# A change to a kernel

A Trainium2 kernel in Tile for eight cores. Each change is traced through the code before it is run; then its result is given, and at the end why.

## The inputs

From the reference program:

~~~python
kernel_name = 'mk_flamingo_gated_d1_seqx_r2_40905b'
~~~

The reference program's inputs, by name, type and shape, before any split over the cores:

~~~text
x: bfloat16 [4, 2048, 512]
ctx_1024: bfloat16 [4, 154, 512]
g_xattn: bfloat16 [1]
g_ffn: bfloat16 [1]
L0_xattn_Wq: bfloat16 [512, 512]
L0_xattn_Wk: bfloat16 [512, 512]
L0_xattn_Wv: bfloat16 [512, 512]
L0_xattn_Wo: bfloat16 [512, 512]
L0_ffn_W_r: bfloat16 [512, 512]
L0_ffn_W_k: bfloat16 [512, 512]
L0_ffn_W_v: bfloat16 [512, 512]
L0_ffn_mu_r: bfloat16 [512]
L0_ffn_mu_k: bfloat16 [512]
~~~

## The kernel

This version passes the check below.

~~~python
import concourse.bass as bass
import concourse.masks as masks
from concourse import mybir
from concourse.libnrt import ArmIdentity
from concourse.kernels.custom_comms.operand import get_peer_info
F = mybir.ActivationFunctionType
A = mybir.AluOpType
BF = mybir.dt.bfloat16
F32 = mybir.dt.float32
POOL = mybir.EngineType.Pool
SP = mybir.EngineType.SP
T = 1024
D = 512
CTX = 154
REM = CTX - 128
H = 16
SCALE = 32 ** -0.5
GROUPS = [[5], [6, 7], [0, 1], [2, 3], [4]]
LIMIT = 75.0
ALL = [list(range(8))]
def input_shard_spec():
    return {
        "x": (("core_a", "core_b"), "hbm", None),
        "ctx_1024": (("core_a", "core_b"), None, None),
    }
def kernel(tc, ins, outs):
    nc = tc.nc
    out = outs[0][:, :, :].rearrange("b (h i p) d -> p (b h) i d", h=2, p=128)
    with (
        tc.sbuf_pool(name="const", bufs=1) as cp,
        tc.sbuf_pool(name="work", bufs=2) as wp,
        tc.psum_pool(name="psA", bufs=2) as pa,
        tc.psum_pool(name="psB", bufs=4) as pb,
    ):
        ctx_a = cp.tile([128, D], BF, name="ctx_a")
        ctx_b = cp.tile([REM, D], BF, name="ctx_b")
        x = cp.tile([128, 8, D], BF, name="x")
        xin = ins["x"][0, :, :].rearrange("(i p) d -> p i d", p=128)
        def wt_load(key, name):
            w = cp.tile([128, 4, D], BF, name=name)
            nc.sync.dma_start_transpose(out=w[:], in_=ins[key][:, :])
            return w
        nc.scalar.dma_start(out=x[:, 4:6, :], in_=xin[:, 4:6, :])
        nc.sync.dma_start(out=ctx_a[:], in_=ins["ctx_1024"][0, 0:128, :])
        nc.sync.dma_start(out=ctx_b[:], in_=ins["ctx_1024"][0, 128:CTX, :])
        nc.scalar.dma_start(out=x[:, 6:8, :], in_=xin[:, 6:8, :])
        wk_t = wt_load("L0_xattn_Wk", "wk_t")
        wq_t = wt_load("L0_xattn_Wq", "wq_t")
        wv_t = wt_load("L0_xattn_Wv", "wv_t")
        nc.scalar.dma_start(out=x[:, 0:4, :], in_=xin[:, 0:4, :])
        wo_t = wt_load("L0_xattn_Wo", "wo_t")
        fr_t = wt_load("L0_ffn_W_r", "fr_t")
        fk_t = wt_load("L0_ffn_W_k", "fk_t")
        fv_t = wt_load("L0_ffn_W_v", "fv_t")
        mu_b = cp.tile([128, 2, 4], BF, name="mu_b")
        g_b = cp.tile([128, 2], BF, name="g_b")
        with nc.allow_non_contiguous_dma(reason="small vectors"):
            nc.gpsimd.dma_start(out=mu_b[:, 0, :], in_=ins["L0_ffn_mu_r"][:].rearrange("(a p) -> p a", p=128))
            nc.gpsimd.dma_start(out=mu_b[:, 1, :], in_=ins["L0_ffn_mu_k"][:].rearrange("(a p) -> p a", p=128))
            nc.gpsimd.dma_start(out=g_b[:, 0:1], in_=ins["g_xattn"][:].unsqueeze(0).to_broadcast([128, 1]))
            nc.gpsimd.dma_start(out=g_b[:, 1:2], in_=ins["g_ffn"][:].unsqueeze(0).to_broadcast([128, 1]))
        ident = cp.tile([128, 128], BF, name="ident")
        masks.make_identity(nc, ident[:])
        mhalf = cp.tile([128, 2], F32, name="mhalf")
        nc.vector.memset(mhalf[:], -0.5)
        mu = cp.tile([128, 2, 4], F32, name="mu")
        nc.vector.tensor_copy(mu[:], mu_b[:])
        tg = cp.tile([128, 2], F32, name="tg")
        nc.scalar.activation(tg[:], g_b[:], F.Tanh)
        tgh = cp.tile([128, 1], F32, name="tgh")
        nc.vector.tensor_scalar(tgh[:], tg[:, 1:2], 0.5, None, op0=A.mult)
        ctx_t = cp.tile([128, 4, CTX], BF, name="ctx_t")
        ctx_r = cp.tile([128, 4, 128], BF, name="ctx_r")
        nc.gpsimd.memset(ctx_r[:], 0.0)
        pt = pb.tile([128, 4, 128], BF, name="tr", tag="B")
        for c in range(4):
            nc.tensor.transpose(pt[:, c, :], ctx_a[:, c * 128 : c * 128 + 128], ident[:])
        nc.vector.tensor_copy(ctx_t[:, :, 0:128], pt[:])
        pt = pb.tile([128, 4, 32], BF, name="tr", tag="B")
        for c in range(4):
            nc.tensor.transpose(pt[:, c, 0:REM], ctx_b[:, c * 128 : c * 128 + 128], ident[0:REM, 0:REM])
        nc.vector.tensor_copy(ctx_t[:, :, 128:CTX], pt[:, :, 0:REM])
        nc.vector.tensor_copy(
            ctx_r[:].rearrange("p a (i k) -> p a i k", i=4)[:, :, :, 0:REM],
            pt[:, :, 0:REM].unsqueeze(2).to_broadcast([128, 4, 4, REM]),
        )
        kz = cp.tile([128, H, 128], BF, name="kz")
        kb = cp.tile([128, 4, 128], BF, name="kb")
        nc.gpsimd.memset(kz[:], 0.0)
        nc.gpsimd.memset(kb[:], 0.0)
        kzv = kz[:].rearrange("p (g i) k -> p g i k", i=4)
        kp = pa.tile([128, 4, 256], F32, name="kp", tag="A")
        for g in range(4):
            for c in range(4):
                nc.tensor.matmul(kp[:, g, 0:CTX], lhsT=wk_t[:, c, g * 128 : g * 128 + 128], rhs=ctx_t[:, c, :], start=(c == 0), stop=(c == 3))
        for i in range(4):
            s = slice(32 * i, 32 * i + 32)
            if i < 2:
                nc.vector.tensor_copy(kzv[s, :, i, :], kp[s, :, 0:128])
            else:
                nc.scalar.copy(kzv[s, :, i, :], kp[s, :, 0:128])
            nc.scalar.copy(kb[s, :, 32 * i : 32 * i + REM], kp[s, :, 128:CTX])
        def score_bound():
            gp = pb.tile([128, 4, 128], F32, name="gp", tag="B")
            for g in range(4):
                for c in range(4):
                    w = wq_t[:, c, g * 128 : g * 128 + 128]
                    nc.tensor.matmul(gp[:, g, :], lhsT=w, rhs=w, start=(c == 0), stop=(c == 3))
            gram = cp.tile([128, 4, 128], BF, name="gram")
            nc.scalar.copy(gram[:], gp[:])
            kn = pb.tile([128, 20], F32, name="kn", tag="B")
            for g in range(4):
                u = pb.tile([128, 4, 128], F32, name="u", tag="B")
                nc.tensor.matmul(u[:], lhsT=gram[:, g, :], rhs=kz[:, 4 * g : 4 * g + 4, :], start=True, stop=True)
                p = wp.tile([128, 4, 128], BF, name="gk")
                nc.vector.tensor_tensor(p[:], u[:], kz[:, 4 * g : 4 * g + 4, :], op=A.mult)
                for i in range(4):
                    nc.tensor.matmul(kn[:, 4 * g + i : 4 * g + i + 1], lhsT=p[:, i, :], rhs=ones[:, 0:1], start=True, stop=True)
            u = pb.tile([128, 4, 128], F32, name="u", tag="B")
            for g in range(4):
                nc.tensor.matmul(u[:, g, :], lhsT=gram[:, g, :], rhs=kb[:, g, :], start=True, stop=True)
            p = wp.tile([128, 4, 128], BF, name="gk")
            nc.vector.tensor_tensor(p[:], u[:], kb[:], op=A.mult)
            for g in range(4):
                nc.tensor.matmul(kn[:, 16 + g : 17 + g], lhsT=p[:, g, :], rhs=ones[:, 0:1], start=True, stop=True)
            top = cp.tile([128, 1], F32, name="top")
            nc.vector.reduce_max(top[:], kn[:], axis=mybir.AxisListType.X)
            bad = cp.tile([128, 1], BF, name="bad")
            nc.vector.tensor_scalar(bad[:], top[:], LIMIT * LIMIT / 16.0, None, op0=A.is_gt)
            cnt = pb.tile([128, 1], F32, name="cnt", tag="B")
            nc.tensor.matmul(cnt[:], lhsT=ones[:], rhs=bad[:], start=True, stop=True)
            nc.vector.tensor_scalar(escale[:], cnt[:], 0.5, SCALE, op0=A.is_lt, op1=A.mult)
        ones = cp.tile([128, 128], BF, name="ones")
        nc.vector.memset(ones[:], 1.0)
        escale = cp.tile([128, 1], F32, name="escale")
        score_bound()
        vm = cp.tile([128, H, 33], BF, name="vm")
        vr = cp.tile([128, 4, 4, 33], BF, name="vr")
        nc.gpsimd.memset(vm[:], 1.0)
        nc.gpsimd.memset(vr[:], 0.0)
        for i in range(4):
            nc.gpsimd.memset(vr[32 * i : 32 * i + REM, :, i, 32:33], 1.0)
        vp = pa.tile([128, 2, D], F32, name="vp", tag="A")
        for c in range(4):
            nc.tensor.matmul(vp[:, 0, :], lhsT=ctx_t[:, c, 0:128], rhs=wv_t[:, c, :], start=(c == 0), stop=(c == 3))
        for c in range(4):
            nc.tensor.matmul(vp[:, 1, :], lhsT=ctx_r[:, c, :], rhs=wv_t[:, c, :], start=(c == 0), stop=(c == 3))
        nc.vector.tensor_scalar(vm[:, :, 0:32], vp[:, 0, :].rearrange("p (h d) -> p h d", h=H), tg[:, 0:1], None, op0=A.mult)
        for i in range(4):
            s = slice(32 * i, 32 * i + REM)
            nc.vector.tensor_scalar(
                vr[s, :, i, 0:32], vp[s, 1, :].rearrange("p (g i d) -> p g i d", g=4, i=4)[:, :, i, :], tg[s, 0:1], None, op0=A.mult)
        stat = cp.tile([128, 2, 8, 6], F32, name="stat")
        mv = cp.tile([128, 2, 8, 2], F32, name="mv")
        ve = cp.tile([128, 2, 8], F32, name="ve")
        rstd = cp.tile([128, 2, 8], F32, name="rstd")
        def ln_stats(w, i, src):
            nc.vector.bn_stats(stat[:, w, i, :], src)
            nc.vector.bn_aggr(mv[:, w, i, :], stat[:, w, i, :])
        def ln_rstd(w, i, n):
            nc.vector.tensor_scalar(ve[:, w, i : i + n], mv[:, w, i : i + n, 1], 1e-5, None, op0=A.add)
            nc.gpsimd.tensor_tensor(rstd[:, w, i : i + n], ve[:, w, i : i + n], mhalf[:, 0:n], op=A.pow)
        def ln_apply(w, i, src, dst):
            nc.vector.tensor_scalar(dst, src, mv[:, w, i, 0:1], rstd[:, w, i : i + 1], op0=A.subtract, op1=A.mult)
        xT = cp.tile([128, 4, T], BF, name="xT")
        qT = cp.tile([128, 4, T], BF, name="qT")
        pm = cp.tile([128, H, T], BF, name="pm")
        pr = cp.tile([128, 4, T], BF, name="pr")
        x2 = x
        nT = cp.tile([128, 4, T + 2], BF, name="nT")
        hs = cp.tile([128, 4], BF, name="hs")
        hr = cp.tile([128, 4], BF, name="hr")
        nc.vector.memset(hr[:], 0.0)
        rx = [cp.tile([128, 7, len(g) * D], BF, name=f"rx{k}") for k, g in enumerate(GROUPS)]
        def ln1(i):
            for k in (i, i + 1):
                ln_stats(0, k, x[:, k, :])
            ln_rstd(0, i, 2)
            for k in (i, i + 1):
                xn = wp.tile([128, D], BF, name="xn")
                ln_apply(0, k, x[:, k, :], xn[:])
                pt = pb.tile([128, 4, 128], BF, name="tr", tag="B")
                for c in range(4):
                    nc.tensor.transpose(pt[:, c, :], xn[:, c * 128 : c * 128 + 128], ident[:])
                nc.scalar.copy(xT[:, :, k * 128 : k * 128 + 128], pt[:])
        def qproj(hf):
            s = slice(hf * 512, hf * 512 + 512)
            for g in range(4):
                ps = pb.tile([128, 512], F32, name="q", tag="B")
                for c in range(4):
                    nc.tensor.matmul(ps[:], lhsT=wq_t[:, c, g * 128 : g * 128 + 128], rhs=xT[:, c, s], start=(c == 0), stop=(c == 3))
                if g % 2:
                    nc.scalar.copy(qT[:, g, s], ps[:])
                else:
                    nc.vector.tensor_copy(qT[:, g, s], ps[:])
        def scores(hf, g):
            s = slice(hf * 512, hf * 512 + 512)
            for j in range(2):
                ps = pa.tile([128, 2, 512], F32, name="s", tag="A")
                for k in range(2):
                    nc.tensor.matmul(ps[:, k, :], lhsT=kz[:, 4 * g + 2 * j + k, :], rhs=qT[:, g, s], start=True, stop=True)
                nc.scalar.activation(pm[:, 4 * g + 2 * j : 4 * g + 2 * j + 2, s], ps[:], F.Exp, scale=escale[:, 0:1])
            if g % 2 == 1:
                ps = pa.tile([128, 2, 512], F32, name="s", tag="A")
                for k in range(2):
                    nc.tensor.matmul(ps[:, k, :], lhsT=kb[:, g - 1 + k, :], rhs=qT[:, g - 1 + k, s], start=True, stop=True)
                nc.scalar.activation(pr[:, g - 1 : g + 1, s], ps[:], F.Exp, scale=escale[:, 0:1])
        def attn_out(i):
            s = slice(i * 128, i * 128 + 128)
            ao = wp.tile([128, D], BF, name="ao")
            for hh in range(2):
                ps = pb.tile([128, 8, 33], F32, name="av", tag="B")
                for k in range(2):
                    nc.tensor.matmul(ps[:, 4 * k : 4 * k + 4, :], lhsT=pr[:, 2 * hh + k, s], rhs=vr[:, 2 * hh + k, :, :], start=(k == 0), stop=False, skip_group_check=True)
                for k in range(8):
                    nc.tensor.matmul(ps[:, k, :], lhsT=pm[:, 8 * hh + k, s], rhs=vm[:, 8 * hh + k, :], start=False, stop=(k == 7), skip_group_check=True)
                rc = wp.tile([128, 8, 1], F32, name="rc")
                nc.vector.reciprocal(rc[:], ps[:, :, 32:33])
                nc.vector.tensor_tensor(
                    ao[:, hh * 256 : hh * 256 + 256].rearrange("p (h d) -> p h d", h=8), ps[:, :, 0:32], rc[:].to_broadcast([128, 8, 32]), op=A.mult)
            pt = pb.tile([128, 4, 128], BF, name="tr", tag="B")
            for c in range(4):
                nc.tensor.transpose(pt[:, c, :], ao[:, c * 128 : c * 128 + 128], ident[:])
            aoT = wp.tile([128, 4, 128], BF, name="aoT")
            nc.scalar.copy(aoT[:], pt[:])
            ps = pb.tile([128, 512], F32, name="o", tag="B")
            for c in range(4):
                nc.tensor.matmul(ps[:], lhsT=aoT[:, c, :], rhs=wo_t[:, c, :], start=(c == 0), stop=(c == 3))
            nc.vector.tensor_tensor(x2[:, i, :], ps[:], x[:, i, :], op=A.add)
            xn = wp.tile([128, D], BF, name="xn2")
            ln_stats(1, i, x2[:, i, :])
            ln_rstd(1, i, 1)
            ln_apply(1, i, x2[:, i, :], xn[:])
            pt = pb.tile([128, 4, 128], BF, name="tr", tag="B")
            for c in range(4):
                nc.tensor.transpose(pt[:, c, :], xn[:, c * 128 : c * 128 + 128], ident[:])
            nc.scalar.copy(nT[:, :, 2 + i * 128 : 2 + i * 128 + 128], pt[:])
        def ffn(k):
            tiles = GROUPS[k]
            n = len(tiles) * 128
            t0 = tiles[0] * 128
            xr = wp.tile([128, 4, 256], BF, name="xr")
            xk = wp.tile([128, 4, 256], BF, name="xk")
            d = wp.tile([128, 4, 256], BF, name="d")
            eng = nc.vector if k == len(GROUPS) - 1 else nc.gpsimd
            eng.tensor_tensor(d[:, :, 0:n], nT[:, :, 2 + t0 : 2 + t0 + n], nT[:, :, 1 + t0 : 1 + t0 + n], op=A.subtract)
            for w, o in ((1, xk), (0, xr)):
                for c in range(4):
                    nc.vector.scalar_tensor_tensor(o[:, c, 0:n], d[:, c, 0:n], mu[:, w, c : c + 1], nT[:, c, 1 + t0 : 1 + t0 + n], op0=A.mult, op1=A.add)
            for j, i in enumerate(tiles):
                s = slice(j * 128, j * 128 + 128)
                ps = pb.tile([128, 4, 128], F32, name="k", tag="B")
                for g in range(4):
                    for c in range(4):
                        nc.tensor.matmul(ps[:, g, :], lhsT=fk_t[:, c, g * 128 : g * 128 + 128], rhs=xk[:, c, s], start=(c == 0), stop=(c == 3))
                rl = wp.tile([128, 4, 128], BF, name="rl")
                nc.scalar.activation(rl[:], ps[:], F.Relu)
                ka = wp.tile([128, 4, 128], BF, name="ka")
                nc.vector.tensor_tensor(ka[:], rl[:], rl[:], op=A.mult)
                ps = pb.tile([128, 512], F32, name="r", tag="B")
                for c in range(4):
                    nc.tensor.matmul(ps[:], lhsT=xr[:, c, s], rhs=fr_t[:, c, :], start=(c == 0), stop=(c == 3))
                th = wp.tile([128, 512], BF, name="th")
                nc.scalar.activation(th[:], ps[:], F.Tanh, scale=0.5)
                ps = pb.tile([128, 512], F32, name="v", tag="B")
                for c in range(4):
                    nc.tensor.matmul(ps[:], lhsT=ka[:, c, :], rhs=fv_t[:, c, :], start=(c == 0), stop=(c == 3))
                u = wp.tile([128, 512], BF, name="u")
                nc.vector.scalar_tensor_tensor(u[:], th[:], 1.0, ps[:], op0=A.add, op1=A.mult)
                nc.vector.tensor_tensor(x2[:, i, :], u[:], x2[:, i, :], op=A.add)
        def send(k, cc, sem):
            for arm in tc.SwitchCoreId([POOL, SP], n=128):
                r = arm.logical % 8
                if r == 0:
                    cc.wait_inc(sem, SEM_TOTAL, acquire=[rx[k][:]])
                    for j, i in enumerate(GROUPS[k]):
                        nc.sync.dma_start(out=out[:, 0, i, :], in_=x2[:, i, :])
                        nc.sync.dma_start(out=out[:, 1:8, i, :], in_=rx[k][:, :, j * D : j * D + D])
                else:
                    to = get_peer_info(arm.pa, ArmIdentity(phys(arm, 0), n=128).pa)
                    cc.remote_dma(rx[k][:, r - 1, :], x2[:, GROUPS[k][0] : GROUPS[k][-1] + 1, :].rearrange("p i d -> p (i d)"), remote_sem=sem, pid=to.peer_pid, routing_id=to.peer_routing_id, dma_engine_mask=to.peer_dma_mask)
        def phys(arm, r):
            want = arm.logical - arm.logical % 8 + r
            return next(k for k in range(128) if ArmIdentity(k, n=128).logical == want)
        def mask_bits(r):
            a = next(ArmIdentity(k, n=128) for k in range(128) if ArmIdentity(k, n=128).logical == r)
            z = ArmIdentity(phys(a, 0), n=128)
            return bin(get_peer_info(a.pa, z.pa).peer_dma_mask).count("1")
        SEM_TOTAL = sum(mask_bits(r) for r in range(1, 8))
        with tc.manual_schedule(engines={POOL}):
            ln1(4)
            ln1(6)
            qproj(1)
            scores(1, 0)
            scores(1, 1)
            ln1(0)
            scores(1, 2)
            scores(1, 3)
            ln1(2)
            qproj(0)
            nc.vector.tensor_scalar(fv_t[:], fv_t[:], tgh[:, 0:1], None, op0=A.mult)
            for g, i in enumerate((7, 4, 5, 6)):
                attn_out(i)
                scores(0, g)
            with tc.collective(replica_groups=ALL, shared_outs=[hr[:], *[t[:] for t in rx]], sems=1 + len(GROUPS)) as cc:
                hsem, *sems = cc.sems
                nc.vector.tensor_copy(hs[:], nT[:, :, T + 1])
                attn_out(0)
                ffn(0)
                attn_out(1)
                ffn(1)
                attn_out(2)
                attn_out(3)
                for arm in tc.SwitchCoreId([POOL], n=128):
                    r = arm.logical % 8
                    if r % 2 == 0:
                        to = get_peer_info(arm.pa, ArmIdentity(phys(arm, r + 1), n=128).pa)
                        cc.remote_dma(hr[:], hs[:], remote_sem=hsem, pid=to.peer_pid, routing_id=to.peer_routing_id, dma_engine_mask=to.peer_dma_mask & -to.peer_dma_mask)
                    else:
                        cc.wait_inc(hsem, 1, acquire=[hr[:]])
                nc.vector.tensor_copy(nT[:, :, 1], hr[:])
                send(0, cc, sems[0])
                send(1, cc, sems[1])
                ffn(2)
                ffn(3)
                send(2, cc, sems[2])
                ffn(4)
                send(3, cc, sems[3])
                send(4, cc, sems[4])
~~~

## The check

Each version is built for the chip and then run in the instruction-level simulator with its race detector on. The run must end, and the outputs must be finite and agree with the reference within bounds. A version can fail by a data race, a semaphore race, a deadlock, NaN or inf, wrong values, a read of memory that it has not written, or a refusal by the build. The simulator fills memory that was never written with NaN and refuses most reads of bytes that still belong to an earlier tile. Tile gives a tile its slot at its first write; tiles of one tag take their slots in the order in which the code first writes them, while other ready work may be reordered; a deadlock over slots is found when the kernel is built.

## Change 1, to the kernel above

~~~diff
--- before.py
+++ after.py
@@ -7,6 +7,9 @@
 A = mybir.AluOpType
 BF = mybir.dt.bfloat16
 F32 = mybir.dt.float32
+PE = mybir.EngineType.PE
+ACT = mybir.EngineType.Activation
+DVE = mybir.EngineType.DVE
 POOL = mybir.EngineType.Pool
 SP = mybir.EngineType.SP
 T = 1024
@@ -30,7 +33,8 @@
         tc.sbuf_pool(name="const", bufs=1) as cp,
         tc.sbuf_pool(name="work", bufs=2) as wp,
         tc.psum_pool(name="psA", bufs=2) as pa,
-        tc.psum_pool(name="psB", bufs=4) as pb,
+        tc.psum_pool(name="psB", bufs=3) as pb,
+        tc.psum_pool(name="psC", bufs=1) as pc,
     ):
         ctx_a = cp.tile([128, D], BF, name="ctx_a")
         ctx_b = cp.tile([REM, D], BF, name="ctx_b")
@@ -55,12 +59,24 @@
         mu_b = cp.tile([128, 2, 4], BF, name="mu_b")
         g_b = cp.tile([128, 2], BF, name="g_b")
         with nc.allow_non_contiguous_dma(reason="small vectors"):
-            nc.gpsimd.dma_start(out=mu_b[:, 0, :], in_=ins["L0_ffn_mu_r"][:].rearrange("(a p) -> p a", p=128))
-            nc.gpsimd.dma_start(out=mu_b[:, 1, :], in_=ins["L0_ffn_mu_k"][:].rearrange("(a p) -> p a", p=128))
-            nc.gpsimd.dma_start(out=g_b[:, 0:1], in_=ins["g_xattn"][:].unsqueeze(0).to_broadcast([128, 1]))
-            nc.gpsimd.dma_start(out=g_b[:, 1:2], in_=ins["g_ffn"][:].unsqueeze(0).to_broadcast([128, 1]))
+            nc.sync.dma_start(out=g_b[:, 0:1], in_=ins["g_xattn"][:].unsqueeze(0).to_broadcast([128, 1]))
+            nc.sync.dma_start(out=g_b[:, 1:2], in_=ins["g_ffn"][:].unsqueeze(0).to_broadcast([128, 1]))
+            nc.sync.dma_start(out=mu_b[:, 0, :], in_=ins["L0_ffn_mu_r"][:].rearrange("(a p) -> p a", p=128))
+            nc.sync.dma_start(out=mu_b[:, 1, :], in_=ins["L0_ffn_mu_k"][:].rearrange("(a p) -> p a", p=128))
         ident = cp.tile([128, 128], BF, name="ident")
         masks.make_identity(nc, ident[:])
+        ctx_r = cp.tile([128, 4, 128], BF, name="ctx_r")
+        kz = cp.tile([128, H, 128], BF, name="kz")
+        kb = cp.tile([128, 4, 128], BF, name="kb")
+        vm = cp.tile([128, H, 33], BF, name="vm")
+        vr = cp.tile([128, 4, 4, 33], BF, name="vr")
+        nc.vector.memset(ctx_r[:], 0.0)
+        nc.gpsimd.memset(kz[:], 0.0)
+        nc.gpsimd.memset(kb[:], 0.0)
+        nc.gpsimd.memset(vm[:, :, 32:33], 1.0)
+        nc.gpsimd.memset(vr[:], 0.0)
+        for i in range(4):
+            nc.gpsimd.memset(vr[32 * i : 32 * i + REM, :, i, 32:33], 1.0)
         mhalf = cp.tile([128, 2], F32, name="mhalf")
         nc.vector.memset(mhalf[:], -0.5)
         mu = cp.tile([128, 2, 4], F32, name="mu")
@@ -70,36 +86,32 @@
         tgh = cp.tile([128, 1], F32, name="tgh")
         nc.vector.tensor_scalar(tgh[:], tg[:, 1:2], 0.5, None, op0=A.mult)
         ctx_t = cp.tile([128, 4, CTX], BF, name="ctx_t")
-        ctx_r = cp.tile([128, 4, 128], BF, name="ctx_r")
-        nc.gpsimd.memset(ctx_r[:], 0.0)
-        pt = pb.tile([128, 4, 128], BF, name="tr", tag="B")
-        for c in range(4):
-            nc.tensor.transpose(pt[:, c, :], ctx_a[:, c * 128 : c * 128 + 128], ident[:])
-        nc.vector.tensor_copy(ctx_t[:, :, 0:128], pt[:])
-        pt = pb.tile([128, 4, 32], BF, name="tr", tag="B")
-        for c in range(4):
-            nc.tensor.transpose(pt[:, c, 0:REM], ctx_b[:, c * 128 : c * 128 + 128], ident[0:REM, 0:REM])
-        nc.vector.tensor_copy(ctx_t[:, :, 128:CTX], pt[:, :, 0:REM])
-        nc.vector.tensor_copy(
-            ctx_r[:].rearrange("p a (i k) -> p a i k", i=4)[:, :, :, 0:REM],
-            pt[:, :, 0:REM].unsqueeze(2).to_broadcast([128, 4, 4, REM]),
-        )
-        kz = cp.tile([128, H, 128], BF, name="kz")
-        kb = cp.tile([128, 4, 128], BF, name="kb")
-        nc.gpsimd.memset(kz[:], 0.0)
-        nc.gpsimd.memset(kb[:], 0.0)
         kzv = kz[:].rearrange("p (g i) k -> p g i k", i=4)
-        kp = pa.tile([128, 4, 256], F32, name="kp", tag="A")
-        for g in range(4):
-            for c in range(4):
-                nc.tensor.matmul(kp[:, g, 0:CTX], lhsT=wk_t[:, c, g * 128 : g * 128 + 128], rhs=ctx_t[:, c, :], start=(c == 0), stop=(c == 3))
-        for i in range(4):
-            s = slice(32 * i, 32 * i + 32)
-            if i < 2:
-                nc.vector.tensor_copy(kzv[s, :, i, :], kp[s, :, 0:128])
-            else:
-                nc.scalar.copy(kzv[s, :, i, :], kp[s, :, 0:128])
-            nc.scalar.copy(kb[s, :, 32 * i : 32 * i + REM], kp[s, :, 128:CTX])
+        def context():
+            pt = pb.tile([128, 4, 128], BF, name="tr", tag="B")
+            for c in range(4):
+                nc.tensor.transpose(pt[:, c, :], ctx_a[:, c * 128 : c * 128 + 128], ident[:])
+            nc.vector.tensor_copy(ctx_t[:, :, 0:128], pt[:])
+            pt = pb.tile([128, 4, 32], BF, name="tr", tag="B")
+            for c in range(4):
+                nc.tensor.transpose(pt[:, c, 0:REM], ctx_b[:, c * 128 : c * 128 + 128], ident[0:REM, 0:REM])
+            nc.vector.tensor_copy(ctx_t[:, :, 128:CTX], pt[:, :, 0:REM])
+            nc.vector.tensor_copy(
+                ctx_r[:].rearrange("p a (i k) -> p a i k", i=4)[:, :, :, 0:REM],
+                pt[:, :, 0:REM].unsqueeze(2).to_broadcast([128, 4, 4, REM]),
+            )
+        def keys():
+            kp = pa.tile([128, 4, 256], F32, name="kp", tag="A")
+            for g in range(4):
+                for c in range(4):
+                    nc.tensor.matmul(kp[:, g, 0:CTX], lhsT=wk_t[:, c, g * 128 : g * 128 + 128], rhs=ctx_t[:, c, :], start=(c == 0), stop=(c == 3))
+            for i in range(4):
+                s = slice(32 * i, 32 * i + 32)
+                if i < 2:
+                    nc.vector.tensor_copy(kzv[s, :, i, :], kp[s, :, 0:128])
+                else:
+                    nc.scalar.copy(kzv[s, :, i, :], kp[s, :, 0:128])
+                nc.scalar.copy(kb[s, :, 32 * i : 32 * i + REM], kp[s, :, 128:CTX])
         def score_bound():
             gp = pb.tile([128, 4, 128], F32, name="gp", tag="B")
             for g in range(4):
@@ -108,7 +120,8 @@
                     nc.tensor.matmul(gp[:, g, :], lhsT=w, rhs=w, start=(c == 0), stop=(c == 3))
             gram = cp.tile([128, 4, 128], BF, name="gram")
             nc.scalar.copy(gram[:], gp[:])
-            kn = pb.tile([128, 20], F32, name="kn", tag="B")
+            yield
+            kn = pc.tile([128, 20], F32, name="kn", tag="C")
             for g in range(4):
                 u = pb.tile([128, 4, 128], F32, name="u", tag="B")
                 nc.tensor.matmul(u[:], lhsT=gram[:, g, :], rhs=kz[:, 4 * g : 4 * g + 4, :], start=True, stop=True)
@@ -116,40 +129,37 @@
                 nc.vector.tensor_tensor(p[:], u[:], kz[:, 4 * g : 4 * g + 4, :], op=A.mult)
                 for i in range(4):
                     nc.tensor.matmul(kn[:, 4 * g + i : 4 * g + i + 1], lhsT=p[:, i, :], rhs=ones[:, 0:1], start=True, stop=True)
+                yield
             u = pb.tile([128, 4, 128], F32, name="u", tag="B")
             for g in range(4):
                 nc.tensor.matmul(u[:, g, :], lhsT=gram[:, g, :], rhs=kb[:, g, :], start=True, stop=True)
             p = wp.tile([128, 4, 128], BF, name="gk")
             nc.vector.tensor_tensor(p[:], u[:], kb[:], op=A.mult)
+            yield
             for g in range(4):
                 nc.tensor.matmul(kn[:, 16 + g : 17 + g], lhsT=p[:, g, :], rhs=ones[:, 0:1], start=True, stop=True)
             top = cp.tile([128, 1], F32, name="top")
             nc.vector.reduce_max(top[:], kn[:], axis=mybir.AxisListType.X)
             bad = cp.tile([128, 1], BF, name="bad")
             nc.vector.tensor_scalar(bad[:], top[:], LIMIT * LIMIT / 16.0, None, op0=A.is_gt)
-            cnt = pb.tile([128, 1], F32, name="cnt", tag="B")
+            cnt = pc.tile([128, 1], F32, name="cnt", tag="C")
             nc.tensor.matmul(cnt[:], lhsT=ones[:], rhs=bad[:], start=True, stop=True)
+            yield
             nc.vector.tensor_scalar(escale[:], cnt[:], 0.5, SCALE, op0=A.is_lt, op1=A.mult)
         ones = cp.tile([128, 128], BF, name="ones")
         nc.vector.memset(ones[:], 1.0)
         escale = cp.tile([128, 1], F32, name="escale")
-        score_bound()
-        vm = cp.tile([128, H, 33], BF, name="vm")
-        vr = cp.tile([128, 4, 4, 33], BF, name="vr")
-        nc.gpsimd.memset(vm[:], 1.0)
-        nc.gpsimd.memset(vr[:], 0.0)
-        for i in range(4):
-            nc.gpsimd.memset(vr[32 * i : 32 * i + REM, :, i, 32:33], 1.0)
-        vp = pa.tile([128, 2, D], F32, name="vp", tag="A")
-        for c in range(4):
-            nc.tensor.matmul(vp[:, 0, :], lhsT=ctx_t[:, c, 0:128], rhs=wv_t[:, c, :], start=(c == 0), stop=(c == 3))
-        for c in range(4):
-            nc.tensor.matmul(vp[:, 1, :], lhsT=ctx_r[:, c, :], rhs=wv_t[:, c, :], start=(c == 0), stop=(c == 3))
-        nc.vector.tensor_scalar(vm[:, :, 0:32], vp[:, 0, :].rearrange("p (h d) -> p h d", h=H), tg[:, 0:1], None, op0=A.mult)
-        for i in range(4):
-            s = slice(32 * i, 32 * i + REM)
-            nc.vector.tensor_scalar(
-                vr[s, :, i, 0:32], vp[s, 1, :].rearrange("p (g i d) -> p g i d", g=4, i=4)[:, :, i, :], tg[s, 0:1], None, op0=A.mult)
+        def values():
+            vp = pa.tile([128, 2, D], F32, name="vp", tag="A")
+            for c in range(4):
+                nc.tensor.matmul(vp[:, 0, :], lhsT=ctx_t[:, c, 0:128], rhs=wv_t[:, c, :], start=(c == 0), stop=(c == 3))
+            for c in range(4):
+                nc.tensor.matmul(vp[:, 1, :], lhsT=ctx_r[:, c, :], rhs=wv_t[:, c, :], start=(c == 0), stop=(c == 3))
+            nc.vector.tensor_scalar(vm[:, :, 0:32], vp[:, 0, :].rearrange("p (h d) -> p h d", h=H), tg[:, 0:1], None, op0=A.mult)
+            for i in range(4):
+                s = slice(32 * i, 32 * i + REM)
+                nc.vector.tensor_scalar(
+                    vr[s, :, i, 0:32], vp[s, 1, :].rearrange("p (g i d) -> p g i d", g=4, i=4)[:, :, i, :], tg[s, 0:1], None, op0=A.mult)
         stat = cp.tile([128, 2, 8, 6], F32, name="stat")
         mv = cp.tile([128, 2, 8, 2], F32, name="mv")
         ve = cp.tile([128, 2, 8], F32, name="ve")
@@ -173,38 +183,39 @@
         nc.vector.memset(hr[:], 0.0)
         rx = [cp.tile([128, 7, len(g) * D], BF, name=f"rx{k}") for k, g in enumerate(GROUPS)]
         def ln1(i):
-            for k in (i, i + 1):
-                ln_stats(0, k, x[:, k, :])
+            xn = wp.tile([128, 2, D], BF, name="xn")
+            for k in range(2):
+                ln_stats(0, i + k, x[:, i + k, :])
             ln_rstd(0, i, 2)
-            for k in (i, i + 1):
-                xn = wp.tile([128, D], BF, name="xn")
-                ln_apply(0, k, x[:, k, :], xn[:])
+            yield
+            for k in range(2):
+                ln_apply(0, i + k, x[:, i + k, :], xn[:, k, :])
+            yield
+            for k in range(2):
                 pt = pb.tile([128, 4, 128], BF, name="tr", tag="B")
                 for c in range(4):
-                    nc.tensor.transpose(pt[:, c, :], xn[:, c * 128 : c * 128 + 128], ident[:])
-                nc.scalar.copy(xT[:, :, k * 128 : k * 128 + 128], pt[:])
+                    nc.tensor.transpose(pt[:, c, :], xn[:, k, c * 128 : c * 128 + 128], ident[:])
+                nc.scalar.copy(xT[:, :, (i + k) * 128 : (i + k) * 128 + 128], pt[:])
+                yield
         def qproj(hf):
             s = slice(hf * 512, hf * 512 + 512)
             for g in range(4):
                 ps = pb.tile([128, 512], F32, name="q", tag="B")
                 for c in range(4):
                     nc.tensor.matmul(ps[:], lhsT=wq_t[:, c, g * 128 : g * 128 + 128], rhs=xT[:, c, s], start=(c == 0), stop=(c == 3))
-                if g % 2:
-                    nc.scalar.copy(qT[:, g, s], ps[:])
-                else:
-                    nc.vector.tensor_copy(qT[:, g, s], ps[:])
-        def scores(hf, g):
+                nc.vector.tensor_copy(qT[:, g, s], ps[:])
+                yield
+        def scores(hf):
             s = slice(hf * 512, hf * 512 + 512)
-            for j in range(2):
-                ps = pa.tile([128, 2, 512], F32, name="s", tag="A")
-                for k in range(2):
-                    nc.tensor.matmul(ps[:, k, :], lhsT=kz[:, 4 * g + 2 * j + k, :], rhs=qT[:, g, s], start=True, stop=True)
-                nc.scalar.activation(pm[:, 4 * g + 2 * j : 4 * g + 2 * j + 2, s], ps[:], F.Exp, scale=escale[:, 0:1])
-            if g % 2 == 1:
-                ps = pa.tile([128, 2, 512], F32, name="s", tag="A")
-                for k in range(2):
-                    nc.tensor.matmul(ps[:, k, :], lhsT=kb[:, g - 1 + k, :], rhs=qT[:, g - 1 + k, s], start=True, stop=True)
-                nc.scalar.activation(pr[:, g - 1 : g + 1, s], ps[:], F.Exp, scale=escale[:, 0:1])
+            for g in range(4):
+                for j in range(3 if g % 2 else 2):
+                    ps = pa.tile([128, 2, 512], F32, name="s", tag="A")
+                    for k in range(2):
+                        lhsT, rhs = (kz[:, 4 * g + 2 * j + k, :], qT[:, g, s]) if j < 2 else (kb[:, g - 1 + k, :], qT[:, g - 1 + k, s])
+                        nc.tensor.matmul(ps[:, k, :], lhsT=lhsT, rhs=rhs, start=True, stop=True)
+                    p = pm[:, 4 * g + 2 * j : 4 * g + 2 * j + 2, s] if j < 2 else pr[:, g - 1 : g + 1, s]
+                    nc.scalar.activation(p, ps[:], F.Exp, scale=escale[:, 0:1])
+                    yield
         def attn_out(i):
             s = slice(i * 128, i * 128 + 128)
             ao = wp.tile([128, D], BF, name="ao")
@@ -218,11 +229,13 @@
                 nc.vector.reciprocal(rc[:], ps[:, :, 32:33])
                 nc.vector.tensor_tensor(
                     ao[:, hh * 256 : hh * 256 + 256].rearrange("p (h d) -> p h d", h=8), ps[:, :, 0:32], rc[:].to_broadcast([128, 8, 32]), op=A.mult)
+            yield
             pt = pb.tile([128, 4, 128], BF, name="tr", tag="B")
             for c in range(4):
                 nc.tensor.transpose(pt[:, c, :], ao[:, c * 128 : c * 128 + 128], ident[:])
             aoT = wp.tile([128, 4, 128], BF, name="aoT")
             nc.scalar.copy(aoT[:], pt[:])
+            yield
             ps = pb.tile([128, 512], F32, name="o", tag="B")
             for c in range(4):
                 nc.tensor.matmul(ps[:], lhsT=aoT[:, c, :], rhs=wo_t[:, c, :], start=(c == 0), stop=(c == 3))
@@ -230,44 +243,53 @@
             xn = wp.tile([128, D], BF, name="xn2")
             ln_stats(1, i, x2[:, i, :])
             ln_rstd(1, i, 1)
+            yield
             ln_apply(1, i, x2[:, i, :], xn[:])
+            yield
             pt = pb.tile([128, 4, 128], BF, name="tr", tag="B")
             for c in range(4):
                 nc.tensor.transpose(pt[:, c, :], xn[:, c * 128 : c * 128 + 128], ident[:])
             nc.scalar.copy(nT[:, :, 2 + i * 128 : 2 + i * 128 + 128], pt[:])
-        def ffn(k):
+        def mix(k):
             tiles = GROUPS[k]
             n = len(tiles) * 128
-            t0 = tiles[0] * 128
+            a = 1 + tiles[0] * 128
             xr = wp.tile([128, 4, 256], BF, name="xr")
             xk = wp.tile([128, 4, 256], BF, name="xk")
             d = wp.tile([128, 4, 256], BF, name="d")
-            eng = nc.vector if k == len(GROUPS) - 1 else nc.gpsimd
-            eng.tensor_tensor(d[:, :, 0:n], nT[:, :, 2 + t0 : 2 + t0 + n], nT[:, :, 1 + t0 : 1 + t0 + n], op=A.subtract)
+            nc.gpsimd.tensor_tensor(d[:, :, 0:n], nT[:, :, a + 1 : a + 1 + n], nT[:, :, a : a + n], op=A.subtract)
+            yield
             for w, o in ((1, xk), (0, xr)):
                 for c in range(4):
-                    nc.vector.scalar_tensor_tensor(o[:, c, 0:n], d[:, c, 0:n], mu[:, w, c : c + 1], nT[:, c, 1 + t0 : 1 + t0 + n], op0=A.mult, op1=A.add)
+                    nc.vector.scalar_tensor_tensor(o[:, c, 0:n], d[:, c, 0:n], mu[:, w, c : c + 1], nT[:, c, a : a + n], op0=A.mult, op1=A.add)
+                if w:
+                    yield
             for j, i in enumerate(tiles):
-                s = slice(j * 128, j * 128 + 128)
-                ps = pb.tile([128, 4, 128], F32, name="k", tag="B")
-                for g in range(4):
-                    for c in range(4):
-                        nc.tensor.matmul(ps[:, g, :], lhsT=fk_t[:, c, g * 128 : g * 128 + 128], rhs=xk[:, c, s], start=(c == 0), stop=(c == 3))
-                rl = wp.tile([128, 4, 128], BF, name="rl")
-                nc.scalar.activation(rl[:], ps[:], F.Relu)
-                ka = wp.tile([128, 4, 128], BF, name="ka")
-                nc.vector.tensor_tensor(ka[:], rl[:], rl[:], op=A.mult)
-                ps = pb.tile([128, 512], F32, name="r", tag="B")
-                for c in range(4):
-                    nc.tensor.matmul(ps[:], lhsT=xr[:, c, s], rhs=fr_t[:, c, :], start=(c == 0), stop=(c == 3))
-                th = wp.tile([128, 512], BF, name="th")
-                nc.scalar.activation(th[:], ps[:], F.Tanh, scale=0.5)
-                ps = pb.tile([128, 512], F32, name="v", tag="B")
-                for c in range(4):
-                    nc.tensor.matmul(ps[:], lhsT=ka[:, c, :], rhs=fv_t[:, c, :], start=(c == 0), stop=(c == 3))
-                u = wp.tile([128, 512], BF, name="u")
-                nc.vector.scalar_tensor_tensor(u[:], th[:], 1.0, ps[:], op0=A.add, op1=A.mult)
-                nc.vector.tensor_tensor(x2[:, i, :], u[:], x2[:, i, :], op=A.add)
+                mixed[i] = xr[:, :, j * 128 : j * 128 + 128], xk[:, :, j * 128 : j * 128 + 128]
+        mixed = {}
+        def ffn(i):
+            xr, xk = mixed[i]
+            ps = pb.tile([128, 4, 128], F32, name="k", tag="B")
+            for g in range(4):
+                for c in range(4):
+                    nc.tensor.matmul(ps[:, g, :], lhsT=fk_t[:, c, g * 128 : g * 128 + 128], rhs=xk[:, c, :], start=(c == 0), stop=(c == 3))
+            rl = wp.tile([128, 4, 128], BF, name="rl")
+            nc.scalar.activation(rl[:], ps[:], F.Relu)
+            ka = wp.tile([128, 4, 128], BF, name="ka")
+            nc.vector.tensor_tensor(ka[:], rl[:], rl[:], op=A.mult)
+            yield
+            ps = pb.tile([128, 512], F32, name="r", tag="B")
+            for c in range(4):
+                nc.tensor.matmul(ps[:], lhsT=xr[:, c, :], rhs=fr_t[:, c, :], start=(c == 0), stop=(c == 3))
+            th = wp.tile([128, 512], BF, name="th")
+            nc.scalar.activation(th[:], ps[:], F.Tanh, scale=0.5)
+            yield
+            ps = pb.tile([128, 512], F32, name="v", tag="B")
+            for c in range(4):
+                nc.tensor.matmul(ps[:], lhsT=ka[:, c, :], rhs=fv_t[:, c, :], start=(c == 0), stop=(c == 3))
+            u = wp.tile([128, 512], BF, name="u")
+            nc.vector.scalar_tensor_tensor(u[:], th[:], 1.0, ps[:], op0=A.add, op1=A.mult)
+            nc.vector.tensor_tensor(x2[:, i, :], u[:], x2[:, i, :], op=A.add)
         def send(k, cc, sem):
             for arm in tc.SwitchCoreId([POOL, SP], n=128):
                 r = arm.logical % 8
@@ -287,43 +309,56 @@
             z = ArmIdentity(phys(a, 0), n=128)
             return bin(get_peer_info(a.pa, z.pa).peer_dma_mask).count("1")
         SEM_TOTAL = sum(mask_bits(r) for r in range(1, 8))
-        with tc.manual_schedule(engines={POOL}):
-            ln1(4)
-            ln1(6)
-            qproj(1)
-            scores(1, 0)
-            scores(1, 1)
-            ln1(0)
-            scores(1, 2)
-            scores(1, 3)
-            ln1(2)
-            qproj(0)
-            nc.vector.tensor_scalar(fv_t[:], fv_t[:], tgh[:, 0:1], None, op0=A.mult)
-            for g, i in enumerate((7, 4, 5, 6)):
-                attn_out(i)
-                scores(0, g)
+        def halo():
+            for arm in tc.SwitchCoreId([POOL], n=128):
+                r = arm.logical % 8
+                if r % 2 == 0:
+                    to = get_peer_info(arm.pa, ArmIdentity(phys(arm, r + 1), n=128).pa)
+                    cc.remote_dma(hr[:], hs[:], remote_sem=hsem, pid=to.peer_pid, routing_id=to.peer_routing_id, dma_engine_mask=to.peer_dma_mask & -to.peer_dma_mask)
+                else:
+                    cc.wait_inc(hsem, 1, acquire=[hr[:]])
+        def run(order, **gens):
+            for word in order.split():
+                next(gens[word], None)
+        with tc.manual_schedule(engines={PE, POOL, ACT, DVE}):
+            l4, l6, l0, l2 = ln1(4), ln1(6), ln1(0), ln1(2)
+            next(l4)
+            context()
+            run("l6 l4", l4=l4, l6=l6)
+            keys()
+            run("l6 l4 l4", l4=l4, l6=l6)
+            sb, q1, q0, s1, s0 = score_bound(), qproj(1), qproj(0), scores(1), scores(0)
+            run("sb l6 l6 q1 sb q1 sb l0 q1 sb q1 sb sb sb", sb=sb, l6=l6, l0=l0, q1=q1)
+            run("s1 l0 sb s1 l2 s1 l0 l0", s1=s1, l0=l0, l2=l2, sb=sb)
+            values()
+            run("s1 l2 s1 l2 l2 s1 q0 s1 q0 s1 q0 s1 q0 s1", s1=s1, l2=l2, q0=q0)
+            nc.vector.tensor_scalar(fv_t[:].rearrange("p a d -> p (a d)"), fv_t[:].rearrange("p a d -> p (a d)"), tgh[:, 0:1], None, op0=A.mult)
+            A_, B_, C_, D_ = (attn_out(i) for i in (7, 4, 5, 6))
+            run("s A s B s A s A B s A B s A C s B C B s C A D s C B D C s D C D C D D",
+                s=s0, A=A_, B=B_, C=C_, D=D_)
+            nc.vector.tensor_copy(hs[:], nT[:, :, T + 1])
             with tc.collective(replica_groups=ALL, shared_outs=[hr[:], *[t[:] for t in rx]], sems=1 + len(GROUPS)) as cc:
                 hsem, *sems = cc.sems
-                nc.vector.tensor_copy(hs[:], nT[:, :, T + 1])
-                attn_out(0)
-                ffn(0)
-                attn_out(1)
-                ffn(1)
-                attn_out(2)
-                attn_out(3)
-                for arm in tc.SwitchCoreId([POOL], n=128):
-                    r = arm.logical % 8
-                    if r % 2 == 0:
-                        to = get_peer_info(arm.pa, ArmIdentity(phys(arm, r + 1), n=128).pa)
-                        cc.remote_dma(hr[:], hs[:], remote_sem=hsem, pid=to.peer_pid, routing_id=to.peer_routing_id, dma_engine_mask=to.peer_dma_mask & -to.peer_dma_mask)
-                    else:
-                        cc.wait_inc(hsem, 1, acquire=[hr[:]])
+                E_, F_, G_, H_ = (attn_out(i) for i in (0, 1, 2, 3))
+                m5, m6 = mix(0), mix(1)
+                run("m5 E m5 m5 m6", E=E_, m5=m5, m6=m6)
+                f5 = ffn(5)
+                run("f E F f m6 E f m6 E F E F", f=f5, E=E_, F=F_, m6=m6)
+                halo()
+                f6, f7 = ffn(6), ffn(7)
+                run("f G E F f g F f G F F G H", f=f6, g=f7, E=E_, F=F_, G=G_, H=H_)
                 nc.vector.tensor_copy(nT[:, :, 1], hr[:])
+                m0, m2, m4 = mix(2), mix(3), mix(4)
+                run("m0 g G H m0 g G G H H H", g=f7, G=G_, H=H_, m0=m0)
+                next(m0, None)
+                f0, f1 = ffn(0), ffn(1)
+                run("f m2 f H f g m2 g m2 g", f=f0, g=f1, H=H_, m2=m2)
                 send(0, cc, sems[0])
                 send(1, cc, sems[1])
-                ffn(2)
-                ffn(3)
+                f2, f3 = ffn(2), ffn(3)
+                run("f m4 f f g m4 m4 g g", f=f2, g=f3, m4=m4)
                 send(2, cc, sems[2])
-                ffn(4)
+                f4 = ffn(4)
+                run("f f f", f=f4)
                 send(3, cc, sems[3])
                 send(4, cc, sems[4])
~~~

### Trace

1. The hunks in order.
 - Names PE, ACT and DVE are added.
 - `psB` drops from 4 to 3 slots, and a one-slot `psC` is added.
 - The small-vector loads move from gpsimd to sync.
 - The tiles and memsets of `ctx_r`, `kz`, `kb`, `vm`, `vr` move up. `vm` is now set only in column 32.
 - `context()`, `keys()` and `values()` wrap old inline blocks.
 - `score_bound` becomes a generator, with `kn` and `cnt` on tag "C".
 - `ln1`, `qproj`, `scores`, `attn_out` become generators. `xn` is now `[128, 2, D]`.
 - `ffn` splits into `mix(k)` and `ffn(i)`, joined through `mixed`.
 - `halo()` and `run()` are added. The scheduled section now fixes the order on PE, POOL, ACT and DVE, and order strings step the generators.

2. PSUM space. Tag A holds `[128, 4, 256]` or `[128, 2, 512]` F32, 4 KiB or two banks, times 2 = 4 banks. Tag B takes 3 banks and tag C 1. The total is 8, and the Trainium skill's page "PSUM — Partial Sum Buffer" gives 8 banks per partition, so it fits exactly.

3. Does the single C slot deadlock? `kn` is last read by `reduce_max(top[:], kn[:]...)`. `cnt` is first written by the matmul with `rhs=bad[:]`, which comes after that read in the code. The slot is free by then, so there is no cycle.

4. Is narrowing the `vm` memset safe? `values()` writes `vm[:, :, 0:32]` and the memset writes `vm[:, :, 32:33]`, together all 33 columns. `values()` runs before any `attn_out`. Covered.

5. Early order. `next(l4)` emits statistics and rstd for tiles 4 and 5, then `context()` runs. "l6 l4" gives l6 step 1 and l4 step 2. After `keys()`, "l6 l4 l4" gives l6 step 2 and l4 steps 3 and 4. The next string has "l6 l6", steps 3 and 4. `ln1` has four working steps, so `xT` columns 512 to 1023 are written before the first `q1`. `xn` has two slots: l4 and l6 hold them, and l0 first writes its own in step 2, after both have been transposed. Nothing is missing here.

6. `score_bound` by steps. Its yields are one after `nc.scalar.copy(gram[:], gp[:])`, one per trip g = 0, 1, 2, 3, one after the `kb` product, and one after the `cnt` matmul: 1 + 4 + 1 + 1 = 7. The line `nc.vector.tensor_scalar(escale[:], cnt[:], 0.5, SCALE, ...)` stands after the seventh yield, so the eighth `next` emits it.

7. How many `sb` calls precede the first `s1`? In "sb l6 l6 q1 sb q1 sb l0 q1 sb q1 sb sb sb" the word `sb` occurs at positions 1, 5, 7, 10, 12, 13, 14: seven times. The seventh call ends at the yield after the `cnt` matmul. `escale` is not written yet.

8. The following string is "s1 l0 sb s1 l2 s1 l0 l0". Its first word emits scores(1) at g = 0, j = 0: two matmuls into `ps`, then `nc.scalar.activation(p, ps[:], F.Exp, scale=escale[:, 0:1])`. The third word, `sb`, is call eight and emits the write of `escale`. Does any earlier line write it? `escale = cp.tile([128, 1], F32, name="escale")` only names the tile. No memset or copy of it is printed, and `score_bound` holds its only write. So the first Exp reads `escale` ahead of its sole write.

9. Could the scheduler turn that round? ACT and DVE are both in `manual_schedule`, but that fixes the order within each engine, not between the two. Even apart from that, dependencies follow the traced order: the Exp comes first, so the later write is ordered after the read, not before it. There is no earlier producer for the Exp to wait on. In the passing version `score_bound()` ran whole before any `scores`, so this exposure is new. The read finds a tile with no written bytes, on every schedule and every core.

10. Remaining counts, `s1` and half 0. `s1` occurs 3 + 7 = 10 times, and `scores` has 2 + 3 + 2 + 3 = 10 steps. l0 has 1 + 3 = 4, l2 has 1 + 3 = 4, with its last before the first `q0`; `q0` has 4. All are complete before `attn_out(7)`.

11. `attn_out` has four yields, so five steps. In the long string A, B, C and D each occur at least five times, and surplus calls return None through `next(gens[word], None)`. `s` occurs 10 times. `hs` is copied after A has written the last column of `nT`.

12. In the collective section, E has 1 + 4 = 5 steps before `halo()`. H has 1 + 4 = 5 before `m2` first reads tile 3 of `nT`, so that read is covered. `nT[:, :, 1]` is filled from `hr` before `m0` starts. Each `mix` has three steps, and `mixed[i]` is set in the third, before the matching `ffn(i)` is first stepped: m5 before f5, m6 before f6, m0 before f0, m2 before f2, m4 before f4.

13. Slots of `xr` and `xk`. m0 reuses the slots of m5 after f5's three steps. m2 reuses those of m6 after f6 and f7 have finished, the last `g` for f7 coming before `f0` starts. m4 writes after f0 and f1 are done. No ring is seen over two slots.

14. `halo()` reads `cc` and `hsem` as closure names bound by the `with` line before the call. The order of `send` on each semaphore matches the old one, and `SEM_TOTAL` is untouched.

15. Weighing. One certain fault: the first Exp of `scores(1)` takes its per-partition scale from `escale` before the eighth step of `score_bound` writes it. It is reached before any collective. NaN from the unwritten scale, or a build-time stop over a tile with no slot, is another form the same fault could take. A refused read of never-written memory is the most direct. The forecast is failure by that read.

Verdict before the run: it reads memory that it has not written, or goes out of bounds (chance of passing: 4 in 100).

### Result

The version read memory that it had not written, or went out of bounds.

~~~text
concourse.bass_interp.WorkerFailure: Worker process crashed during simulation: 1 (exit code 1), 2 (exit code 1), 3 (exit code 1), 4 (exit code 1), 5 (exit code 1), 6 (exit code 1), 7 (exit code 1), 8 (exit code 1)
Worker 1 raised RuntimeError: Attempt to read data for sbuf tensor escale_167 (id: 30) accessed memory that's uninitialized
(The other workers' errors are in this exception's `raised`, and on stderr.)
~~~

## Trying a fix

Step 8 of the trace found this fault: the uninitialized sbuf tensor `escale_167` is `escale`, read by the first `s1` after only seven `sb` calls. All eight workers stop alike. The repair must supply the eighth `sb` call ahead of that `s1`.

~~~diff
--- before.py
+++ after.py
@@ -330,5 +330,5 @@
             sb, q1, q0, s1, s0 = score_bound(), qproj(1), qproj(0), scores(1), scores(0)
             run("sb l6 l6 q1 sb q1 sb l0 q1 sb q1 sb sb sb", sb=sb, l6=l6, l0=l0, q1=q1)
-            run("s1 l0 sb s1 l2 s1 l0 l0", s1=s1, l0=l0, l2=l2, sb=sb)
+            run("sb s1 l0 s1 l2 s1 l0 l0", s1=s1, l0=l0, l2=l2, sb=sb)
             values()
             run("s1 l2 s1 l2 l2 s1 q0 s1 q0 s1 q0 s1 q0 s1", s1=s1, l2=l2, q0=q0)
~~~

The eighth `sb` now emits the only write of `escale` before the first Exp, which then waits for it. The words keep their counts, and no tile or slot is added. The write needs only `cnt`, whose matmul already stands earlier on PE, so no cycle arises. The later strings recount as complete before their readers. What remains is a fault in the collective part, which the first stop hid. Chance of passing: 88 in 100.

The patched version passed the check.

The patch cures the fault, and the run shows none in the collective part, where the forecast said that one "remains". The order of the `s1` matmuls on PE is kept; given up is only the second `l0` step's place ahead of the `escale` write on DVE. "All eight workers stop alike" goes beyond the message: eight exit codes are printed, but only Worker 1's error. The patched version was not run on a chip.

## Why change 1 failed

The rule that decides is the stated check, a read of memory not written, with the order taken from the code. Before the change, the plain call `score_bound()` ran to its end ahead of any `scores` call, and so protected the Exp. A chip would be harmed too, by the code: the first Exp would scale its scores by whatever bytes the slot held. This was not run on a chip.

The trace in hindsight. The forecast was right, and by the real cause; steps 6 to 8 decided it. Step 14 is false in a detail: "closure names bound by the `with` line" holds for `cc`, but `hsem` is bound by `hsem, *sems = cc.sems`, still before `halo()`. The recounts of `s1`, `l0`, `l2`, the `attn_out` steps and the `mix` steps agree with the code. The result settles which form step 15 left open: a refused read, not NaN or a build stop. Since the patched version passes with only this reorder, it also raises no simulator complaint over the slots and columns of steps 10 to 13.

To carry over. When a straight-line helper becomes a generator stepped by an order string, count its yields and check that the call which emits each write comes before the first consumer of that write in the string.
